# Column layout of the routed-token rows in the mixture-of-experts stage of a perceiver layer

A Trainium2 kernel in Tile, reviewed for correctness before it was run.

## The reference

~~~python
import numpy as np
import jax
import jax.numpy as jnp
def _softmax(x, axis=-1):
    return jax.nn.softmax(x, axis=axis)
def _gelu(x):
    return jax.nn.gelu(x, approximate=True)
def _silu(x):
    return jax.nn.silu(x)
def _sigmoid(x):
    return jax.nn.sigmoid(x)
def _layernorm(x, axis=-1, eps=1e-05):
    m = jnp.mean(x, axis=axis, keepdims=True)
    v = jnp.var(x, axis=axis, keepdims=True)
    return (x - m) / jnp.sqrt(v + eps)
def _scatter_add(tgt, idx, src, axis=0):
    return tgt.at[idx].add(src)
def _segment_sum(src, seg, n):
    return jax.ops.segment_sum(src, seg, n)
kernel_name = 'mk_perceiver_d1_seqx_r2_348fa1'
def setup_inputs(seed: int=0):
    np.random.seed(seed)
    _w = jnp.asarray
    def _rec_inputs():
        import jax
        import jax.numpy as jnp
        _rk = jax.random.key(seed)
        x = -0.0003929 + 0.9999 * jax.random.normal(jax.random.fold_in(_rk, 1), (32, 32, 512), jnp.float32)
        _lenS = 32 - jax.random.randint(jax.random.fold_in(_rk, 7), (32,), 0, max(1, 32 // 4) + 1, jnp.int32)
        _lenS2 = 257 - jax.random.randint(jax.random.fold_in(_rk, 8), (32,), 0, max(1, 257 // 4) + 1, jnp.int32)
        _ctx_768P = jax.random.normal(jax.random.fold_in(_rk, 11), (32, 16, 384), jnp.float32)
        _ctx_768c = jax.random.dirichlet(jax.random.fold_in(_rk, 511), 0.3 * jnp.ones((16,), jnp.float32), (32, 257))
        _ctx_768t = jnp.einsum('bsk,bkd->bsd', _ctx_768c, _ctx_768P)
        _ctx_768t = _ctx_768t * jax.lax.rsqrt(jnp.mean(jnp.square(_ctx_768t)) + 1e-12) * 0.953939
        ctx_768 = -7.36909e-05 + 0.999899 * (_ctx_768t + 0.3 * jax.random.normal(jax.random.fold_in(_rk, 611), (32, 257, 384), jnp.float32))
        return (x, ctx_768)
    x, ctx_768 = _rec_inputs()
    def _L0_xattn_setup():
        import jax, jax.numpy as jnp
        import numpy as np
        EPS = 1e-05
        def layernorm(x, g, b):
            mu = jnp.mean(x, axis=-1, keepdims=True)
            var = jnp.mean(jnp.square(x - mu), axis=-1, keepdims=True)
            return (x - mu) * jax.lax.rsqrt(var + EPS) * g + b
        key = jax.random.key(seed)
        ks = jax.random.split(key, 12)
        B, L1, L2 = (8, 1024, 1024)
        D1, D2, E = (512, 384, 512)
        s1, s2, se = (D1 ** (-0.5), D2 ** (-0.5), E ** (-0.5))
        return {'modality1': jax.random.normal(ks[0], (B, L1, D1), jnp.float32), 'modality2': jax.random.normal(ks[1], (B, L2, D2), jnp.float32), 'ln1_g': jnp.ones((D1,), jnp.float32), 'ln1_b': jnp.zeros((D1,), jnp.float32), 'ln2_g': jnp.ones((D2,), jnp.float32), 'ln2_b': jnp.zeros((D2,), jnp.float32), 'Wq': jax.random.normal(ks[2], (D1, E), jnp.float32) * s1, 'bq': jax.random.normal(ks[3], (E,), jnp.float32) * 0.01, 'Wk': jax.random.normal(ks[4], (D2, E), jnp.float32) * s2, 'bk': jax.random.normal(ks[5], (E,), jnp.float32) * 0.01, 'Wv': jax.random.normal(ks[6], (D2, E), jnp.float32) * s2, 'bv': jax.random.normal(ks[7], (E,), jnp.float32) * 0.01, 'Wo': jax.random.normal(ks[8], (E, D1), jnp.float32) * se, 'bo': jax.random.normal(ks[9], (D1,), jnp.float32) * 0.01}
    _L0_xattn_all = _L0_xattn_setup()
    _L0_xattn_in = {k: v for k, v in _L0_xattn_all.items() if k in ('ln1_g', 'ln1_b', 'ln2_g', 'ln2_b', 'Wq', 'bq', 'Wk', 'bk', 'Wv', 'bv', 'Wo', 'bo')}
    del _L0_xattn_all
    def _L0_attn_setup():
        import jax, jax.numpy as jnp
        import numpy as np
        EMBED_DIM = 512
        NUM_HEADS = 16
        HEAD_DIM = EMBED_DIM // NUM_HEADS
        def apply_rope(x):
            B, T, H, D = x.shape
            half = D // 2
            theta = 10000.0 ** (-jnp.arange(half, dtype=x.dtype) / half)
            freqs = jnp.arange(T, dtype=x.dtype)[:, None] * theta[None, :]
            cos = freqs.reshape(1, T, 1, half)
            sin = jnp.sin(freqs).reshape(1, T, 1, half)
            cos = jnp.cos(freqs).reshape(1, T, 1, half)
            x1, x2 = (x[..., :half], x[..., half:])
            return jnp.concatenate([x1 * cos - x2 * sin, x1 * sin + x2 * cos], axis=-1)
        key = jax.random.key(seed)
        ks = jax.random.split(key, 9)
        s = 1.0 / np.sqrt(EMBED_DIM)
        inp = {'x': jax.random.normal(ks[0], (4, 1024, EMBED_DIM), dtype=jnp.float32), 'Wq': jax.random.uniform(ks[1], (EMBED_DIM, EMBED_DIM), jnp.float32, -s, s), 'bq': jnp.zeros((EMBED_DIM,), jnp.float32), 'Wk': jax.random.uniform(ks[2], (EMBED_DIM, EMBED_DIM), jnp.float32, -s, s), 'bk': jnp.zeros((EMBED_DIM,), jnp.float32), 'Wv': jax.random.uniform(ks[3], (EMBED_DIM, EMBED_DIM), jnp.float32, -s, s), 'bv': jnp.zeros((EMBED_DIM,), jnp.float32), 'Wo': jax.random.uniform(ks[4], (EMBED_DIM, EMBED_DIM), jnp.float32, -s, s), 'bo': jnp.zeros((EMBED_DIM,), jnp.float32)}
        return inp
    _L0_attn_all = _L0_attn_setup()
    _L0_attn_in = {k: v for k, v in _L0_attn_all.items() if k in ('Wq', 'bq', 'Wk', 'bk', 'Wv', 'bv', 'Wo', 'bo')}
    del _L0_attn_all
    def _L0_ffn_setup():
        import jax, jax.numpy as jnp
        import numpy as np
        DIM = 512
        NUM_EXPERTS = 8
        ACTIVE_EXPERTS = 2
        EXPERT_DIM = 1024
        key = jax.random.key(seed)
        k1, k2, k3, k4 = jax.random.split(key, 4)
        x = jax.random.normal(k1, (1, 1024, DIM), dtype=jnp.float32)
        gate_w = jax.random.normal(k2, (NUM_EXPERTS, DIM), dtype=jnp.float32) * 0.02
        balance_bias = jnp.zeros((NUM_EXPERTS,), dtype=jnp.float32)
        w1 = jax.random.normal(k3, (NUM_EXPERTS, EXPERT_DIM, DIM), dtype=jnp.float32) * 0.02
        w2 = jax.random.normal(k4, (NUM_EXPERTS, DIM, EXPERT_DIM), dtype=jnp.float32) * 0.02
        return {'x': x, 'gate_w': gate_w, 'balance_bias': balance_bias, 'w1': w1, 'w2': w2}
    _L0_ffn_all = _L0_ffn_setup()
    _L0_ffn_in = {k: v for k, v in _L0_ffn_all.items() if k in ('gate_w', 'balance_bias', 'w1', 'w2')}
    del _L0_ffn_all
    return {'x': x, 'ctx_768': ctx_768, 'L0_xattn_ln1_g': _L0_xattn_in['ln1_g'], 'L0_xattn_ln1_b': _L0_xattn_in['ln1_b'], 'L0_xattn_ln2_g': _L0_xattn_in['ln2_g'], 'L0_xattn_ln2_b': _L0_xattn_in['ln2_b'], 'L0_xattn_Wq': _L0_xattn_in['Wq'], 'L0_xattn_bq': _L0_xattn_in['bq'], 'L0_xattn_Wk': _L0_xattn_in['Wk'], 'L0_xattn_bk': _L0_xattn_in['bk'], 'L0_xattn_Wv': _L0_xattn_in['Wv'], 'L0_xattn_bv': _L0_xattn_in['bv'], 'L0_xattn_Wo': _L0_xattn_in['Wo'], 'L0_xattn_bo': _L0_xattn_in['bo'], 'L0_attn_Wq': _L0_attn_in['Wq'], 'L0_attn_bq': _L0_attn_in['bq'], 'L0_attn_Wk': _L0_attn_in['Wk'], 'L0_attn_bk': _L0_attn_in['bk'], 'L0_attn_Wv': _L0_attn_in['Wv'], 'L0_attn_bv': _L0_attn_in['bv'], 'L0_attn_Wo': _L0_attn_in['Wo'], 'L0_attn_bo': _L0_attn_in['bo'], 'L0_ffn_gate_w': _L0_ffn_in['gate_w'], 'L0_ffn_balance_bias': _L0_ffn_in['balance_bias'], 'L0_ffn_w1': _L0_ffn_in['w1'], 'L0_ffn_w2': _L0_ffn_in['w2']}
def reference(x, ctx_768, L0_xattn_ln1_g, L0_xattn_ln1_b, L0_xattn_ln2_g, L0_xattn_ln2_b, L0_xattn_Wq, L0_xattn_bq, L0_xattn_Wk, L0_xattn_bk, L0_xattn_Wv, L0_xattn_bv, L0_xattn_Wo, L0_xattn_bo, L0_attn_Wq, L0_attn_bq, L0_attn_Wk, L0_attn_bk, L0_attn_Wv, L0_attn_bv, L0_attn_Wo, L0_attn_bo, L0_ffn_gate_w, L0_ffn_balance_bias, L0_ffn_w1, L0_ffn_w2):
    import jax
    import jax.numpy as jnp
    def _L0_xattn_ref(modality1, modality2, ln1_g, ln1_b, ln2_g, ln2_b, Wq, bq, Wk, bk, Wv, bv, Wo, bo):
        import jax, jax.numpy as jnp
        import numpy as np
        EPS = 1e-05
        def layernorm(x, g, b):
            mu = jnp.mean(x, axis=-1, keepdims=True)
            var = jnp.mean(jnp.square(x - mu), axis=-1, keepdims=True)
            return (x - mu) * jax.lax.rsqrt(var + EPS) * g + b
        E = Wq.shape[1]
        scaling = E ** (-0.5)
        x1 = layernorm(modality1, ln1_g, ln1_b)
        x2 = layernorm(modality2, ln2_g, ln2_b)
        q = x1 @ Wq + bq
        k = x2 @ Wk + bk
        v = x2 @ Wv + bv
        scores = jnp.einsum('bqe,bke->bqk', q, k) * scaling
        attn = jax.nn.softmax(scores, axis=-1)
        ctx = jnp.einsum('bqk,bke->bqe', attn, v)
        return ctx @ Wo + bo
    def _L0_attn_ref(x, Wq, bq, Wk, bk, Wv, bv, Wo, bo):
        import jax, jax.numpy as jnp
        import numpy as np
        EMBED_DIM = 512
        NUM_HEADS = 16
        HEAD_DIM = EMBED_DIM // NUM_HEADS
        def apply_rope(x):
            B, T, H, D = x.shape
            half = D // 2
            theta = 10000.0 ** (-jnp.arange(half, dtype=x.dtype) / half)
            freqs = jnp.arange(T, dtype=x.dtype)[:, None] * theta[None, :]
            cos = freqs.reshape(1, T, 1, half)
            sin = jnp.sin(freqs).reshape(1, T, 1, half)
            cos = jnp.cos(freqs).reshape(1, T, 1, half)
            x1, x2 = (x[..., :half], x[..., half:])
            return jnp.concatenate([x1 * cos - x2 * sin, x1 * sin + x2 * cos], axis=-1)
        B, T, C = x.shape
        H, D = (NUM_HEADS, HEAD_DIM)
        q = (x @ Wq.T + bq).reshape(B, T, H, D)
        k = (x @ Wk.T + bk).reshape(B, T, H, D)
        v = (x @ Wv.T + bv).reshape(B, T, H, D)
        q = apply_rope(q)
        k = apply_rope(k)
        scores = jnp.einsum('bthd,bshd->bhts', q, k) / np.sqrt(D).astype(x.dtype)
        attn = jax.nn.softmax(scores, axis=-1)
        out = jnp.einsum('bhts,bshd->bthd', attn, v).reshape(B, T, C)
        return out @ Wo.T + bo
    def _L0_ffn_ref(x, gate_w, balance_bias, w1, w2):
        import jax, jax.numpy as jnp
        import numpy as np
        DIM = 512
        NUM_EXPERTS = 8
        ACTIVE_EXPERTS = 2
        EXPERT_DIM = 1024
        B, S, D = x.shape
        T = B * S
        xf = x.reshape(T, D)
        gate_logits = jnp.einsum('td,ed->te', xf, gate_w)
        gate_scores = jax.nn.sigmoid(gate_logits + balance_bias)
        topk_scores, topk_idx = jax.lax.top_k(gate_scores, ACTIVE_EXPERTS)
        topk_scores = topk_scores / (topk_scores.sum(axis=-1, keepdims=True) + 1e-06)
        comb = jnp.zeros((T, NUM_EXPERTS), dtype=x.dtype)
        comb = comb.at[jnp.arange(T)[:, None], topk_idx].add(topk_scores)
        h = jax.nn.silu(jnp.einsum('td,ehd->teh', xf, w1))
        expert_out = jnp.einsum('teh,edh->ted', h, w2)
        out = jnp.einsum('te,ted->td', comb, expert_out)
        return out.reshape(B, S, D)
    x = x + _L0_xattn_ref(_layernorm(x, axis=-1), ctx_768, L0_xattn_ln1_g, L0_xattn_ln1_b, L0_xattn_ln2_g, L0_xattn_ln2_b, L0_xattn_Wq, L0_xattn_bq, L0_xattn_Wk, L0_xattn_bk, L0_xattn_Wv, L0_xattn_bv, L0_xattn_Wo, L0_xattn_bo)
    x = x + _L0_attn_ref(_layernorm(x, axis=-1), L0_attn_Wq, L0_attn_bq, L0_attn_Wk, L0_attn_bk, L0_attn_Wv, L0_attn_bv, L0_attn_Wo, L0_attn_bo)
    x = x + _L0_ffn_ref(_layernorm(x, axis=-1), L0_ffn_gate_w, L0_ffn_balance_bias, L0_ffn_w1, L0_ffn_w2)
    return x
_drawn_inputs = setup_inputs
def setup_inputs(seed=0):
    import zlib
    import numpy as np
    out = dict(_drawn_inputs(seed))
    spreads = {'L0_xattn_ln1_g': (1.0, 0.2),
     'L0_xattn_ln1_b': (0.0, 0.376),
     'L0_xattn_ln2_g': (1.0, 0.2),
     'L0_xattn_ln2_b': (0.0, 0.1),
     'L0_attn_bq': (0.0, 0.8),
     'L0_attn_bk': (0.0, 0.8),
     'L0_attn_bv': (0.0, 0.1),
     'L0_attn_bo': (0.0, 0.1),
     'L0_ffn_balance_bias': (0.0, 0.1)}
    factors = {'L0_xattn_bq': 27.769,
     'L0_xattn_bk': 64.0,
     'L0_xattn_bv': 5.362,
     'L0_xattn_bo': 4.322,
     'L0_attn_Wq': 3.067,
     'L0_attn_Wk': 2.801}
    for name, (base, spread) in spreads.items():
        noise = np.random.default_rng([zlib.crc32(name.encode()), seed]).standard_normal(out[name].shape)
        drawn = base * np.exp(spread * noise) if base else spread * noise
        out[name] = jnp.asarray(drawn.astype(out[name].dtype))
    for name, factor in factors.items():
        out[name] = (out[name] * factor).astype(out[name].dtype)
    return out
~~~

## The kernel before

This version read memory that it had not written, or went out of bounds:

~~~text
RuntimeError: Attempt to read data for sbuf tensor fy_3498 (id: 480) accessed memory that's potentially conflicting with
  - aq_501 (line 129, id: 107)
~~~

~~~python
from contextlib import ExitStack
import concourse.bass as bass
import concourse.tile as tile
from concourse import mybir
from concourse.bass import ts
from concourse.masks import make_identity
from concourse._compat import with_exitstack
F32 = mybir.dt.float32
I32 = mybir.dt.int32
U32 = mybir.dt.uint32
AF = mybir.ActivationFunctionType
ALU = mybir.AluOpType
AX = mybir.AxisListType
PSUM = bass.MemoryType.PSUM
P = 128
EPS = 1e-5
T = 32
S = 257
NK = 256
D = 512
DC = 384
KD = D // P
KC = DC // P
HD = 32
NH = D // HD
NTT = 8
NE = 8
FF = 1024
KF = FF // P
LIST = NTT * P
CAP = 384
YI, YC, YW = D, D + 4, D + 16
XSCALE = D ** -0.5
ASCALE = HD ** -0.5
G1, B1, G2, B2, BQ, BK, BV, NCOL = 0, 4, 8, 11, 14, 18, 22, 26
RBO, RAQ, RAK, RAV, RAO, RBB, NROW = 0, 512, 1024, 1536, 2048, 2560, 2568
CCOS, CSIN, CTRI, NCON = 0, 32, 64, 128
@with_exitstack
def tile_perceiver_layer(
    ctx: ExitStack,
    tc: tile.TileContext,
    x: bass.AP,
    ctx_768: bass.AP,
    cols: bass.AP,
    rows: bass.AP,
    consts: bass.AP,
    xWq: bass.AP,
    xWkT: bass.AP,
    xWv: bass.AP,
    xWo: bass.AP,
    aWqT: bass.AP,
    aWkT: bass.AP,
    aWvT: bass.AP,
    aWoT: bass.AP,
    gateT: bass.AP,
    w1T: bass.AP,
    w2T: bass.AP,
    out: bass.AP,
):
    nc = tc.nc
    cpool = ctx.enter_context(tc.tile_pool(name="const", bufs=1))
    xpool = ctx.enter_context(tc.tile_pool(name="xres", bufs=1))
    spool = ctx.enter_context(tc.tile_pool(name="small", bufs=4))
    ewp = ctx.enter_context(tc.tile_pool(name="experts", bufs=3))
    ps = ctx.enter_context(tc.tile_pool(name="ps", bufs=4, space=PSUM))
    x_sb = xpool.tile([P, NTT, D], F32, name="x_sb")
    for t in range(NTT):
        nc.sync.dma_start(x_sb[:, t, :], x[ts(t, P), :])
    col = cpool.tile([P, NCOL], F32, name="col")
    nc.sync.dma_start(col, cols)
    con = cpool.tile([P, NCON], F32, name="con")
    nc.sync.dma_start(con, consts)
    gw = cpool.tile([P, KD, NE], F32, name="gw")
    nc.sync.dma_start(gw, gateT.rearrange("(k p) e -> p k e", p=P))
    ident = cpool.tile([P, P], F32, name="ident")
    make_identity(nc, ident)
    mhalf = cpool.tile([P, 16], F32, name="mhalf")
    nc.gpsimd.memset(mhalf, -0.5)
    def evac_scale_bias(i, o, src, scale, bias):
        if i % 2 == 0:
            nc.scalar.activation(o, src, AF.Identity, bias=bias, scale=scale)
        else:
            nc.vector.tensor_scalar(o, src, scale, bias, ALU.mult, ALU.add)
    def evac(i, o, src):
        if i % 2 == 0:
            nc.scalar.copy(o, src)
        else:
            nc.vector.tensor_copy(o, src)
    def rstd_of(mv, n):
        ve = spool.tile([P, n], F32, tag="ve", name="ve")
        nc.vector.tensor_scalar_add(ve, mv[:, :, 1], EPS)
        rs = spool.tile([P, n], F32, tag="rs", name="rs")
        nc.gpsimd.tensor_tensor(rs, ve, mhalf[:, :n], ALU.pow)
        return rs
    def stats_of(src, mv):
        st = spool.tile([P, nc.vector.BN_STATS_DIM], F32, tag="st", name="st")
        nc.vector.bn_stats(st, src)
        nc.vector.bn_aggr(mv, st)
    def normalize(o, src):
        mv = spool.tile([P, 1, 2], F32, tag="mv1", name="mv")
        stats_of(src, mv[:, 0, :])
        rs = rstd_of(mv, 1)
        nc.vector.tensor_scalar(
            o, src, mv[:, 0, 0:1], rs, ALU.subtract, ALU.mult
        )
    def load_expert(dst, src):
        for k in range(2):
            n = src.shape[0] // 2
            nc.gpsimd.dma_start(
                dst.rearrange("p (h r) -> p h r", h=2)[:, k, :].rearrange(
                    "p (k f) -> p k f", f=src.shape[1]
                ),
                src[ts(k, n), :].rearrange("(k p) f -> p k f", p=P),
            )
    def expert_weights(e, ewp=ewp):
        w1 = ewp.tile([P, KD * FF], F32, tag="ew", name="w1")
        load_expert(w1, w1T[e])
        w2 = ewp.tile([P, KF * D], F32, tag="ew", name="w2")
        load_expert(w2, w2T[e])
        return (
            w1.rearrange("p (k f) -> p k f", f=FF),
            w2.rearrange("p (k f) -> p k f", f=D),
        )
    with ExitStack() as attn:
        wp = attn.enter_context(tc.tile_pool(name="weights", bufs=4))
        rp = attn.enter_context(tc.tile_pool(name="rows", bufs=1))
        def load_weight(src, name):
            k, n = src.shape[0] // P, src.shape[1]
            w = wp.tile([P, KD, D], F32, tag="w", name=name)
            wv = w.rearrange("p k d -> p (k d)")[:, : k * n].rearrange(
                "p (k n) -> p k n", n=n
            )
            nc.scalar.dma_start(wv, src.rearrange("(k p) n -> p k n", p=P))
            return wv
        wq = load_weight(xWq, "wq")
        wkT = load_weight(xWkT, "wkT")
        wv = load_weight(xWv, "wv")
        wo = load_weight(xWo, "wo")
        row = rp.tile([P, NROW], F32, name="row")
        nc.scalar.dma_start(row, rows.broadcast_to([P, NROW]))
        with ExitStack() as xa:
            fm = xa.enter_context(tc.tile_pool(name="fm", bufs=2))
            qp = xa.enter_context(tc.tile_pool(name="qp", bufs=1))
            cx = xa.enter_context(tc.tile_pool(name="cx", bufs=2))
            wk = xa.enter_context(tc.tile_pool(name="xwork", bufs=2))
            ps2 = xa.enter_context(tc.tile_pool(name="psx", bufs=4, space=PSUM))
            q2T = qp.tile([P, KC, NTT * P], F32, name="q2T")
            qb = qp.tile([P, NTT], F32, name="qb")
            def load_ctx(g):
                n = cx.tile([P, 4, 2, DC], F32, tag="n", name="n")
                for b in range(4):
                    nc.sync.dma_start(
                        n[:, b],
                        ctx_768[4 * g + b, 0:NK, :].rearrange(
                            "(p c) d -> p c d", c=2
                        ),
                    )
                nl = cx.tile([P, DC], F32, tag="nl", name="nl")
                for b in range(4):
                    nc.sync.dma_start(
                        nl[ts(b, T), :],
                        ctx_768[4 * g + b, NK : NK + 1, :].broadcast_to([T, DC]),
                    )
                return n, nl
            loaded = {0: load_ctx(0), 1: load_ctx(1)}
            for h in range(2):
                x1T = fm.tile([P, KD, 4 * P], F32, tag="fm", name="x1T")
                for i in range(4):
                    t = 4 * h + i
                    y = wk.tile([P, D], F32, tag="y", bufs=3, name="y")
                    normalize(y, x_sb[:, t, :])
                    y2 = wk.tile([P, D], F32, tag="y", bufs=3, name="y2")
                    normalize(y2, y)
                    pt = ps2.tile([P, KD, P], F32, tag="pt", name="pt")
                    for k in range(KD):
                        nc.tensor.transpose(pt[:, k, :], y2[:, ts(k, P)], ident)
                    for k in range(KD):
                        evac_scale_bias(
                            k,
                            x1T[:, k, ts(i, P)],
                            pt[:, k, :],
                            col[:, G1 + k : G1 + k + 1],
                            col[:, B1 + k : B1 + k + 1],
                        )
                qT = fm.tile([P, KD, 4 * P], F32, tag="fm", name="qT")
                for e in range(KD):
                    pq = ps.tile([P, D], F32, tag="ps", name="pq")
                    for k in range(KD):
                        nc.tensor.matmul(
                            pq, wq[:, k, ts(e, P)], x1T[:, k, :],
                            start=(k == 0), stop=(k == KD - 1),
                        )
                    nc.scalar.activation(
                        qT[:, e, :], pq, AF.Identity,
                        bias=col[:, BQ + e : BQ + e + 1],
                    )
                for c in range(KC):
                    pq = ps.tile([P, D], F32, tag="ps", name="pq2")
                    for e in range(KD):
                        nc.tensor.matmul(
                            pq, wkT[:, e, ts(c, P)], qT[:, e, :],
                            start=(e == 0), stop=(e == KD - 1),
                        )
                    evac(c, q2T[:, c, ts(h, 4 * P)], pq)
                pb = ps.tile([P, D], F32, tag="ps", name="pb")
                for i in range(4):
                    for e in range(KD):
                        nc.tensor.matmul(
                            pb[:, i : i + 1],
                            qT[:, e, ts(i, P)],
                            col[:, BK + e : BK + e + 1],
                            start=(e == 0), stop=(e == KD - 1),
                        )
                nc.vector.tensor_copy(qb[:, ts(h, 4)], pb[:, 0:4])
            aq = load_weight(aWqT, "aq")
            ak = load_weight(aWkT, "ak")
            experts = {0: expert_weights(0)}
            for h in range(2):
                cT = fm.tile([P, KD, 4 * P], F32, tag="fm", name="cT")
                for i in range(4):
                    g = 4 * h + i
                    n, nl = loaded.pop(g)
                    mv = spool.tile([P, 9, 2], F32, tag="mv9", name="mv9")
                    for r in range(8):
                        stats_of(n[:, r // 2, r % 2, :], mv[:, r, :])
                    stats_of(nl, mv[:, 8, :])
                    rs = rstd_of(mv, 9)
                    for r in range(9):
                        v = n[:, r // 2, r % 2, :] if r < 8 else nl
                        nc.vector.tensor_scalar(
                            v, v, mv[:, r, 0:1], rs[:, r : r + 1],
                            ALU.subtract, ALU.mult,
                        )
                    x2T = cx.tile([P, KC, 4, S], F32, tag="x2T", name="x2T")
                    for c in range(KC):
                        sc = col[:, G2 + c : G2 + c + 1]
                        bi = col[:, B2 + c : B2 + c + 1]
                        for bp in range(2):
                            pt = ps2.tile([P, 2, 2, P], F32, tag="pt", name="pt")
                            for j in range(4):
                                nc.tensor.transpose(
                                    pt[:, j // 2, j % 2, :],
                                    n[:, 2 * bp + j // 2, j % 2, ts(c, P)],
                                    ident,
                                )
                            evac_scale_bias(
                                c + bp,
                                x2T[:, c, 2 * bp : 2 * bp + 2, 0:NK],
                                pt.rearrange("p b c k -> p b (c k)"),
                                sc, bi,
                            )
                    pt = ps2.tile([P, 4, P], F32, tag="pt", name="ptl")
                    for c in range(KC):
                        nc.tensor.transpose(pt[:, c, :], nl[:, ts(c, P)], ident)
                    for c in range(KC):
                        nc.vector.tensor_scalar(
                            x2T[:, c, :, NK : NK + 1],
                            pt[:, c, :].rearrange("p (b q) -> p b q", q=T)[:, :, 0:1],
                            col[:, G2 + c : G2 + c + 1],
                            col[:, B2 + c : B2 + c + 1],
                            ALU.mult, ALU.add,
                        )
                    pscore = ps.tile([P, D], F32, tag="ps", name="pscore")
                    for c in range(KC):
                        for b in range(4):
                            nc.tensor.matmul(
                                pscore[ts(b, T), 0:S],
                                q2T[:, c, g * P + b * T : g * P + (b + 1) * T],
                                x2T[:, c, b, :],
                                start=(c == 0), stop=(c == KC - 1),
                            )
                    sc = wk.tile([P, S], F32, tag="sc", name="sc")
                    nc.vector.tensor_scalar_add(sc, pscore[:, 0:S], qb[:, g : g + 1])
                    mx = spool.tile([P, 1], F32, tag="mx", name="mx")
                    nc.vector.reduce_max(mx, sc, axis=AX.X)
                    nm = spool.tile([P, 1], F32, tag="nm", name="nm")
                    nc.vector.tensor_scalar_mul(nm, mx, -XSCALE)
                    ex = wk.tile([P, S], F32, tag="ex", name="ex")
                    sm = spool.tile([P, 1], F32, tag="sm", name="sm")
                    nc.scalar.activation(
                        ex, sc, AF.Exp, bias=nm, scale=XSCALE, accum_out=sm
                    )
                    rc = spool.tile([P, 1], F32, tag="rc", name="rc")
                    nc.vector.reciprocal(rc, sm)
                    el = spool.tile([P, 1], F32, tag="el", name="el")
                    nc.vector.tensor_mul(el, ex[:, NK : NK + 1], rc)
                    pt = ps2.tile([P, 4, P], F32, tag="pt", name="pte")
                    for c in range(2):
                        nc.tensor.transpose(pt[:, c, :], ex[:, ts(c, P)], ident)
                    eT = wk.tile([P, 2, P], F32, tag="eT", name="eT")
                    nc.scalar.copy(eT, pt[:, 0:2, :])
                    pc = ps.tile([P, D], F32, tag="ps", name="pc")
                    for c in range(2):
                        for b in range(4):
                            nc.tensor.matmul(
                                pc[ts(b, T), 0:DC],
                                eT[:, c, ts(b, T)],
                                n[:, b, c, :],
                                start=(c == 0), stop=(c == 1),
                            )
                    cm = wk.tile([P, DC], F32, tag="y", bufs=3, name="cm")
                    nc.scalar.activation(cm, pc[:, 0:DC], AF.Copy, scale=rc)
                    cr = wk.tile([P, DC], F32, tag="y", bufs=3, name="cr")
                    nc.vector.scalar_tensor_tensor(
                        cr, nl, el, cm, op0=ALU.mult, op1=ALU.add
                    )
                    if g + 2 < NTT:
                        loaded[g + 2] = load_ctx(g + 2)
                    pt = ps2.tile([P, 4, P], F32, tag="pt", name="ptc")
                    for c in range(KC):
                        nc.tensor.transpose(pt[:, c, :], cr[:, ts(c, P)], ident)
                    for c in range(KC):
                        evac_scale_bias(
                            c,
                            cT[:, c, ts(i, P)],
                            pt[:, c, :],
                            col[:, G2 + c : G2 + c + 1],
                            col[:, B2 + c : B2 + c + 1],
                        )
                vT = fm.tile([P, KD, 4 * P], F32, tag="fm", name="vT")
                for e in range(KD):
                    pv = ps.tile([P, D], F32, tag="ps", name="pv")
                    for c in range(KC):
                        nc.tensor.matmul(
                            pv, wv[:, c, ts(e, P)], cT[:, c, :],
                            start=(c == 0), stop=(c == KC - 1),
                        )
                    nc.scalar.activation(
                        vT[:, e, :], pv, AF.Identity,
                        bias=col[:, BV + e : BV + e + 1],
                    )
                for i in range(4):
                    t = 4 * h + i
                    po = ps.tile([P, D], F32, tag="ps", name="po")
                    for e in range(KD):
                        nc.tensor.matmul(
                            po, vT[:, e, ts(i, P)], wo[:, e, :],
                            start=(e == 0), stop=(e == KD - 1),
                        )
                    ob = wk.tile([P, D], F32, tag="y", bufs=3, name="ob")
                    nc.vector.tensor_add(ob, po, row[:, RBO : RBO + D])
                    nc.vector.tensor_add(x_sb[:, t, :], x_sb[:, t, :], ob)
        av = load_weight(aWvT, "av")
        ao = load_weight(aWoT, "ao")
        with ExitStack() as sa:
            wk = sa.enter_context(tc.tile_pool(name="swork", bufs=2))
            psq = sa.enter_context(tc.tile_pool(name="psq", bufs=1, space=PSUM))
            for t in range(NTT):
                y = wk.tile([P, D], F32, tag="y", name="sy")
                normalize(y, x_sb[:, t, :])
                pt = ps.tile([P, KD, P], F32, tag="ps", name="spt")
                for k in range(KD):
                    nc.tensor.transpose(pt[:, k, :], y[:, ts(k, P)], ident)
                yT = wk.tile([P, KD, P], F32, tag="yT", name="yT")
                nc.scalar.copy(yT, pt)
                qk = wk.tile([P, 2, D], F32, tag="qk", name="qk")
                for j, (w, r) in enumerate(((aq, RAQ), (ak, RAK))):
                    pp = ps.tile([P, D], F32, tag="ps", name="pp")
                    for k in range(KD):
                        nc.tensor.matmul(
                            pp, yT[:, k, :], w[:, k, :],
                            start=(k == 0), stop=(k == KD - 1),
                        )
                    nc.vector.tensor_add(qk[:, j, :], pp, row[:, r : r + D])
                v = wk.tile([P, D], F32, tag="v", name="v")
                pp = ps.tile([P, D], F32, tag="ps", name="ppv")
                for k in range(KD):
                    nc.tensor.matmul(
                        pp, yT[:, k, :], av[:, k, :],
                        start=(k == 0), stop=(k == KD - 1),
                    )
                nc.vector.tensor_add(v, pp, row[:, RAV : RAV + D])
                qk3 = qk.rearrange("p j (h d) -> p (j h) d", d=HD)
                r1 = wk.tile([P, 2 * NH, HD], F32, tag="r1", name="r1")
                r2 = wk.tile([P, 2 * NH, HD], F32, tag="r2", name="r2")
                hh = HD // 2
                def per_head(c, n):
                    return con[:, c : c + n].unsqueeze(1).to_broadcast([P, 2 * NH, n])
                nc.gpsimd.tensor_tensor(r1, qk3, per_head(CCOS, HD), ALU.mult)
                nc.vector.tensor_tensor(
                    r2[:, :, 0:hh], qk3[:, :, hh:HD], per_head(CSIN, hh), ALU.mult
                )
                nc.vector.tensor_tensor(
                    r2[:, :, hh:HD], qk3[:, :, 0:hh], per_head(CSIN + hh, hh), ALU.mult
                )
                nc.vector.tensor_tensor(r1, r1, r2, ALU.add)
                r1f = r1.rearrange("p h d -> p (h d)")
                qkT = wk.tile([P, 2 * KD, P], F32, tag="qkT", name="qkT")
                for j in range(2):
                    pt = ps.tile([P, KD, P], F32, tag="ps", name="spt2")
                    for k in range(KD):
                        nc.tensor.transpose(
                            pt[:, k, :], r1f[:, ts(KD * j + k, P)], ident
                        )
                    nc.scalar.copy(qkT[:, ts(j, KD), :], pt)
                pq = psq.tile([P, 4, KD, P], F32, tag="pq", name="pqs")
                for k in range(KD):
                    for b in range(4):
                        for m in range(4):
                            nc.tensor.matmul(
                                pq[ts(b, T), m, 0, ts(k, T)],
                                qkT[ts(m, HD), k, ts(b, T)],
                                qkT[ts(m, HD), KD + k, ts(b, T)],
                                start=True, stop=True,
                            )
                sv = pq[:, :, 0, :].rearrange("p m (k s) -> p m k s", s=T)
                mx = spool.tile([P, 4, KD], F32, tag="smx", name="smx")
                nc.vector.tensor_reduce(mx, sv, AX.X, ALU.max)
                ex = wk.tile([P, NH, T], F32, tag="sex", name="sex")
                nc.vector.tensor_tensor(
                    ex.rearrange("p (m k) s -> p m k s", k=KD),
                    sv,
                    mx.unsqueeze(3).to_broadcast([P, 4, KD, T]),
                    ALU.subtract,
                )
                nc.scalar.activation(ex, ex, AF.Exp, scale=ASCALE)
                sm = spool.tile([P, NH], F32, tag="ssm", name="ssm")
                nc.vector.reduce_sum(sm, ex, axis=AX.X)
                rc = spool.tile([P, NH], F32, tag="src", name="src")
                nc.vector.reciprocal(rc, sm)
                at = wk.tile([P, NH, T], F32, tag="at", name="at")
                nc.vector.tensor_tensor(
                    at, ex, rc.unsqueeze(2).to_broadcast([P, NH, T]), ALU.mult
                )
                aT = wk.tile([P, NH, T], F32, tag="aT", name="aT")
                nc.vector.transpose(
                    aT.rearrange("p h q -> p (h q)"), at.rearrange("p h s -> p (h s)")
                )
                po = psq.tile([P, 4, KD, P], F32, tag="pq", name="pos")
                for k in range(KD):
                    for m in range(4):
                        for b in range(4):
                            hd = 4 * k + m
                            nc.tensor.matmul(
                                po[ts(m, HD), b, 0, ts(k, T)],
                                v[ts(b, T), ts(hd, HD)],
                                aT[ts(b, T), KD * m + k, :],
                                start=True, stop=True,
                            )
                oT = wk.tile([P, KD, 4, T], F32, tag="oT", name="oT")
                nc.vector.tensor_copy(
                    oT.rearrange("p k b q -> p b k q"),
                    po[:, :, 0, :].rearrange("p b (k q) -> p b k q", q=T),
                )
                pp = ps.tile([P, D], F32, tag="ps", name="ppo")
                for k in range(KD):
                    nc.tensor.matmul(
                        pp, oT[:, k].rearrange("p b q -> p (b q)"), ao[:, k, :],
                        start=(k == 0), stop=(k == KD - 1),
                    )
                ob = wk.tile([P, D], F32, tag="sob", name="sob")
                nc.vector.tensor_add(ob, pp, row[:, RAO : RAO + D])
                nc.vector.tensor_add(x_sb[:, t, :], x_sb[:, t, :], ob)
        bb = cpool.tile([P, NE], F32, name="bb")
        nc.vector.tensor_copy(bb, row[:, RBB : RBB + NE])
    rt = ctx.enter_context(tc.tile_pool(name="route", bufs=2))
    keep = ctx.enter_context(tc.tile_pool(name="keep", bufs=1))
    fw = ctx.enter_context(tc.tile_pool(name="fwork", bufs=2))
    hp = ctx.enter_context(tc.tile_pool(name="hid", bufs=2))
    psf = ctx.enter_context(tc.tile_pool(name="psf", bufs=4, space=PSUM))
    dp = ctx.enter_context(tc.tile_pool(name="lists", bufs=1, space=bass.MemoryType.DRAM))
    xs_d = dp.tile([NE * LIST, YW], F32, name="xs_d")
    iof = keep.tile([P, NE], F32, name="iof")
    nc.gpsimd.iota(
        iof, pattern=[[1, NE]], base=0, channel_multiplier=0,
        allow_small_or_imprecise_dtypes=True,
    )
    ebase = keep.tile([P, NE], F32, name="ebase")
    nc.gpsimd.iota(
        ebase, pattern=[[LIST, NE]], base=0, channel_multiplier=0,
        allow_small_or_imprecise_dtypes=True,
    )
    slot = keep.tile([P, LIST // P], F32, name="slot")
    nc.gpsimd.iota(
        slot, pattern=[[P, LIST // P]], base=0, channel_multiplier=1,
        allow_small_or_imprecise_dtypes=True,
    )
    tok = keep.tile([P, NTT], I32, name="tok")
    nc.gpsimd.iota(tok, pattern=[[P, NTT]], base=0, channel_multiplier=1)
    ones = keep.tile([P, P], F32, name="ones")
    nc.gpsimd.memset(ones, 1.0)
    before = keep.tile([P, P], F32, name="before")
    nc.gpsimd.affine_select(
        out=before, in_=ones, pattern=[[1, P]], base=0, channel_multiplier=-1,
        compare_op=ALU.is_gt, fill=0.0,
    )
    for t in range(NTT):
        nc.sync.dma_start(out[ts(t, P), :], x_sb[:, t, :])
    scatters = []
    cum = None
    for t in range(NTT):
        y = rt.tile([P, YW], F32, tag="fy", bufs=4, name="fy")
        normalize(y[:, 0:D], x_sb[:, t, :])
        pt = ps.tile([P, KD, P], F32, tag="ps", name="fpt")
        for k in range(KD):
            nc.tensor.transpose(pt[:, k, :], y[:, ts(k, P)], ident)
        yT = rt.tile([P, KD, P], F32, tag="fyT", name="fyT")
        evac(t, yT, pt)
        pg = psf.tile([P, D], F32, tag="psf", name="pg")
        for k in range(KD):
            nc.tensor.matmul(
                pg[:, 0:NE], yT[:, k, :], gw[:, k, :],
                start=(k == 0), stop=(k == KD - 1),
            )
        lg = rt.tile([P, NE], F32, tag="lg", name="lg")
        nc.vector.tensor_add(lg, pg[:, 0:NE], bb)
        top = rt.tile([P, 8], F32, tag="top", name="top")
        nc.vector.max(top, lg)
        best = rt.tile([P, 8], U32, tag="best", name="best")
        nc.vector.max_index(best, top, lg)
        m = rt.tile([P, 2, NE], F32, tag="m", name="m")
        nc.vector.tensor_tensor(
            m,
            iof.unsqueeze(1).to_broadcast([P, 2, NE]),
            best[:, 0:2].unsqueeze(2).to_broadcast([P, 2, NE]),
            ALU.is_equal,
        )
        mk = rt.tile([P, NE], F32, tag="mk", name="mk")
        nc.vector.tensor_add(mk, m[:, 0, :], m[:, 1, :])
        pr = psf.tile([P, D], F32, tag="psf", name="pr")
        nc.tensor.matmul(pr[:, 0:NE], before, mk, start=True, stop=(cum is None))
        if cum is not None:
            nc.tensor.matmul(pr[:, 0:NE], ones, cum, start=False, stop=True)
            nxt = keep.tile([P, NE], F32, name=f"cum{t}")
            nc.gpsimd.tensor_tensor(nxt, cum, mk, ALU.add)
            cum = nxt
        else:
            cum = keep.tile([P, NE], F32, name="cum0")
            nc.gpsimd.tensor_copy(cum, mk)
        dst = rt.tile([P, NE], F32, tag="dst", name="dst")
        nc.vector.tensor_add(dst, pr[:, 0:NE], ebase)
        dm = rt.tile([P, 2, NE], F32, tag="dm", name="dm")
        nc.vector.tensor_tensor(
            dm, m, dst.unsqueeze(1).to_broadcast([P, 2, NE]), ALU.mult
        )
        place = rt.tile([P, 2], F32, tag="place", name="place")
        nc.vector.tensor_reduce(place, dm, AX.X, ALU.add)
        pi = rt.tile([P, 2], I32, tag="pi", bufs=4, name="pi")
        nc.vector.tensor_copy(pi, place)
        en = rt.tile([P, 2], F32, tag="en", name="en")
        nc.scalar.activation(en, top[:, 0:2], AF.Exp, scale=-1.0)
        nc.vector.tensor_scalar_add(en, en, 1.0)
        sg = rt.tile([P, 2], F32, tag="sg2", name="sg2")
        nc.vector.reciprocal(sg, en)
        den = rt.tile([P, 1], F32, tag="den", name="den")
        nc.vector.reduce_sum(den, sg, axis=AX.X)
        nc.vector.tensor_scalar_add(den, den, 1e-6)
        rden = rt.tile([P, 1], F32, tag="rden", name="rden")
        nc.vector.reciprocal(rden, den)
        c2 = rt.tile([P, 2], F32, tag="c2", name="c2")
        nc.vector.tensor_scalar_mul(c2, sg, rden)
        cb = rt.tile([P, NE], F32, tag="cb", name="cb")
        nc.vector.tensor_scalar_mul(cb, m[:, 0, :], c2[:, 0:1])
        nc.vector.scalar_tensor_tensor(
            y[:, YC : YC + NE], m[:, 1, :], c2[:, 1:2], cb, op0=ALU.mult, op1=ALU.add
        )
        nc.gpsimd.tensor_copy(y[:, YI : YI + 1].bitcast(I32), tok[:, t : t + 1])
        nc.gpsimd.memset(y[:, YI + 1 : YC], 0.0)
        for j in range(2):
            s = nc.gpsimd.indirect_dma_start(
                out=xs_d[:, :],
                out_offset=bass.IndirectOffsetOnAxis(ap=pi[:, j : j + 1], axis=0),
                in_=y,
                in_offset=None,
                bounds_check=NE * LIST - 1,
                oob_is_err=False,
            )
            for p in scatters:
                tc.declare_no_dep(s.ins, p.ins, reason="rows of their own")
            scatters.append(s)
    pn = psf.tile([P, D], F32, tag="psf", name="pn")
    nc.tensor.matmul(pn[:, 0:NE], ones, cum, start=True, stop=True)
    cnt = keep.tile([P, NE], F32, name="cnt")
    nc.vector.tensor_copy(cnt, pn[:, 0:NE])
    most = keep.tile([P, 1], F32, name="most")
    nc.vector.reduce_max(most, cnt, axis=AX.X)
    mosti = keep.tile([P, 1], I32, name="mosti")
    nc.vector.tensor_copy(mosti, most)
    full = [P, NE, LIST // P]
    taken = keep.tile(full, I32, name="taken")
    nc.vector.tensor_tensor(
        taken,
        slot.unsqueeze(1).to_broadcast(full),
        cnt.unsqueeze(2).to_broadcast(full),
        ALU.is_lt,
    )
    idx = keep.tile(full, I32, name="idx")
    nc.gpsimd.iota(
        idx, pattern=[[0, NE], [0, LIST // P]], base=NTT * P, channel_multiplier=1
    )
    def expert_rows(e, w1, w2, c0, nb):
        n = nb * P
        xs = fw.tile([P, CAP // P, YW], F32, tag="xs", name="xs")
        r0 = e * LIST + c0 * P
        nc.sync.dma_start(
            xs[:, 0:nb, :],
            xs_d[r0 : r0 + n, :].rearrange("(c p) w -> p c w", p=P),
        )
        nc.vector.copy_predicated(
            idx[:, e, c0 : c0 + nb],
            taken[:, e, c0 : c0 + nb],
            xs[:, 0:nb, YI : YI + 1].rearrange("p c o -> p (c o)").bitcast(I32),
        )
        xT = fw.tile([P, KD, CAP], F32, tag="xT", name="xT")
        for c in range(nb):
            pt = ps.tile([P, KD, P], F32, tag="ps", name="xpt")
            for k in range(KD):
                nc.tensor.transpose(pt[:, k, :], xs[:, c, ts(k, P)], ident)
            evac(c, xT[:, :, ts(c, P)], pt)
        hT = hp.tile([P, KF, CAP], F32, tag="hT", name="hT")
        for f in range(KF):
            ph = ps.tile([P, D], F32, tag="ps", name="ph")
            for k in range(KD):
                nc.tensor.matmul(
                    ph[:, 0:n], w1[:, k, ts(f, P)], xT[:, k, 0:n],
                    start=(k == 0), stop=(k == KD - 1),
                )
            sg = fw.tile([P, CAP], F32, tag="sg", bufs=3, name="sg")
            nc.scalar.activation(sg[:, 0:n], ph[:, 0:n], AF.Sigmoid)
            nc.vector.tensor_mul(hT[:, f, 0:n], ph[:, 0:n], sg[:, 0:n])
        for c in range(nb):
            po = psf.tile([P, D], F32, tag="psf", name="fpo")
            for f in range(KF):
                nc.tensor.matmul(
                    po, hT[:, f, ts(c, P)], w2[:, f, :],
                    start=(f == 0), stop=(f == KF - 1),
                )
            ob = fw.tile([P, D], F32, tag="fob", bufs=3, name="fob")
            nc.vector.tensor_scalar_mul(ob, po, xs[:, c, YC + e : YC + e + 1])
            nc.gpsimd.indirect_dma_start(
                out=out,
                out_offset=bass.IndirectOffsetOnAxis(
                    ap=idx[:, e, c0 + c : c0 + c + 1], axis=0
                ),
                in_=ob,
                in_offset=None,
                bounds_check=NTT * P + P - 1,
                oob_is_err=True,
                compute_op=ALU.add,
            )
    lw = ctx.enter_context(tc.tile_pool(name="long", bufs=2))
    nmax = nc.values_load(mosti[0:1, 0:1], min_val=0, max_val=NTT * P)
    for c0 in range(CAP // P, LIST // P, CAP // P):
        with tc.If(nmax > c0 * P):
            for e in range(NE):
                w1, w2 = expert_weights(e, lw)
                expert_rows(e, w1, w2, c0, min(CAP // P, LIST // P - c0))
    for e in range(NE):
        w1, w2 = experts.pop(e)
        if e + 1 < NE:
            experts[e + 1] = expert_weights(e + 1)
        expert_rows(e, w1, w2, 0, CAP // P)
def kernel(**inputs):
    import numpy as np
    import concourse.bacc as bacc
    from concourse.bass_utils import run_bass_kernel_spmd
    a = {k: np.asarray(v) for k, v in inputs.items()}
    def feat(name):
        return a[name].reshape(-1, P).T
    half = HD // 2
    theta = np.float32(10000.0) ** (-np.arange(half, dtype=np.float32) / half)
    freq = np.arange(T, dtype=np.float32)[:, None] * theta[None, :]
    cos, sin = np.cos(freq), np.sin(freq)
    rope = np.concatenate([cos, cos, -sin, sin], axis=1)
    tri = np.tril(np.ones((NE, NE)), -1).reshape(1, NE * NE)
    consts = np.concatenate(
        [np.tile(rope, (P // T, 1)), np.tile(tri, (P, 1))], axis=1
    )
    named = {
        "x": a["x"].reshape(NTT * P, D),
        "ctx_768": a["ctx_768"],
        "cols": np.concatenate(
            [feat("L0_xattn_" + n) for n in ("ln1_g", "ln1_b", "ln2_g", "ln2_b", "bq", "bk", "bv")],
            axis=1,
        ),
        "rows": np.concatenate(
            [a[n] for n in ("L0_xattn_bo", "L0_attn_bq", "L0_attn_bk", "L0_attn_bv", "L0_attn_bo", "L0_ffn_balance_bias")]
        ).reshape(1, NROW),
        "consts": consts.astype(np.float32),
        "xWq": a["L0_xattn_Wq"],
        "xWkT": a["L0_xattn_Wk"].T,
        "xWv": a["L0_xattn_Wv"],
        "xWo": a["L0_xattn_Wo"],
        "aWqT": a["L0_attn_Wq"].T,
        "aWkT": a["L0_attn_Wk"].T,
        "aWvT": a["L0_attn_Wv"].T,
        "aWoT": a["L0_attn_Wo"].T,
        "gateT": a["L0_ffn_gate_w"].T,
        "w1T": a["L0_ffn_w1"].transpose(0, 2, 1),
        "w2T": a["L0_ffn_w2"].transpose(0, 2, 1),
    }
    nc = bacc.Bacc("TRN2", target_bir_lowering=False, num_devices=1)
    arrays, args = {}, {}
    for name, v in named.items():
        v = np.ascontiguousarray(v)
        arrays[f"in_{name}_dram"] = v
        args[name] = nc.dram_tensor(
            f"in_{name}_dram", v.shape, mybir.dt.from_np(v.dtype), kind="ExternalInput"
        ).ap()
    args["out"] = nc.dram_tensor(
        "out_0_dram", (NTT * P + P, D), F32, kind="ExternalOutput"
    ).ap()
    with tile.TileContext(nc) as tc:
        tile_perceiver_layer(tc, **args)
    r = run_bass_kernel_spmd(nc, [arrays], core_ids=[0])
    return r.results[0]["out_0_dram"][: NTT * P].reshape(a["x"].shape)
~~~

## The change

Each token's routed row holds 512 normalised features, its token number, padding and eight per-expert combine weights. The row is scattered into one DRAM list per chosen expert, `xs_d`. The change moves the weights to the last eight columns, so that the features, the index, a zeroed gap and the weights fill all 528 columns. Each expert then reads a fixed block of its list, runs its two matmuls and adds the weighted result back into `out`. Slots past the expert's count are sent to spare rows after the real output.

~~~diff
--- before.py
+++ after.py
@@ -28,9 +28,9 @@
 FF = 1024
 KF = FF // P
 LIST = NTT * P
 CAP = 384
-YI, YC, YW = D, D + 4, D + 16
+YI, YC, YW = D, D + 8, D + 16
 XSCALE = D ** -0.5
 ASCALE = HD ** -0.5
 G1, B1, G2, B2, BQ, BK, BV, NCOL = 0, 4, 8, 11, 14, 18, 22, 26
 RBO, RAQ, RAK, RAV, RAO, RBB, NROW = 0, 512, 1024, 1536, 2048, 2560, 2568
~~~

## The check

The check is the build for the chip, then a run in the instruction-level simulator with its race detector on. The run must end, and the outputs must be finite and agree with the reference within bounds. The ways it can end:

A. it passes
B. a data race: two accesses to the same memory (SBUF, PSUM or DRAM) that nothing orders, a PSUM bank conflict among them
C. a semaphore race: a wait that different increments can meet, or an increment or clear that is not ordered with a wait and can change what the wait sees
D. deadlock or hang: instructions wait on each other for ever, whether the build finds the cycle, the simulator stops, or the run times out
E. NaN or inf turns up in an output or on the way
F. wrong values: finite, but they differ from the reference by more than the check allows
G. a read of memory that was never written or still holds another tile's data, or an access out of bounds
H. the build refuses the kernel: no space, an operand or instruction that the hardware rules do not allow, or a check of the builder such as low-precision accumulation
I. the chip stops the program with an error

## The review, before the run

**The changed columns.** `YI, YC, YW = D, D + 8, D + 16` gives 512, 520 and 528.
- `normalize(y[:, 0:D], ...)` writes 0–511.
- The bitcast copy of `tok` writes 512.
- `memset(y[:, YI + 1 : YC], 0.0)` writes 513–519.
- `y[:, YC : YC + NE]` writes 520–527.

Nothing of `fy` stays unwritten. The old hole, 524–527, is what the scatter read from `aq`'s former bytes. The reader `xs[:, c, YC + e : YC + e + 1]` reaches 527 at most. No shape changes, so space and slots are as in the version that built.

**Already simulated.** `fy` lay in `aq`'s old space, and `aq` is read until the last self-attention trip. The previous run therefore got through both attentions without a fault. On rereading, these hold:
- the key order `(p c)` matches the two `eT` chunks;
- the interleaved score groups sit in different quadrants;
- the 32×32 transposes match head index `4 * k + m`.

**Routing, not yet simulated past the first scatter.**
- `before` keeps j > p, so `pr` counts earlier tokens, and `ones` with `cum` adds earlier trips.
- `place` stays below 8192, which is exact in fp32. Destinations are distinct.
- `cnt` is the final column sum. `slot` = 128c + p matches `"(c p) w -> p c w"`.
- Token numbers travel as raw bits, and `copy_predicated` selects without arithmetic.

**Scatter ordering.** `declare_no_dep` removes edges among the 16 scatters. Their rows really differ, so only a detector that compares the whole `xs_d[:, :]` pattern would object. The `xs` load must still be ordered after all 16. No line shown proves that the history keeps every writer. This is a real but smaller doubt.

**Accumulation into `out`.** Inside one DMA the indices are unique: real tokens are distinct, and the defaults are 1024 + p. Different DMAs hit the same rows, and no dependency is waived there. The maximum index is 1151, equal to the bound.

**Least trust: rows of `xs_d` that nobody writes.** `xs_d = dp.tile([NE * LIST, YW], ...)` is never initialised. The scatters write exactly 1024 × 2 = 2048 rows. The unconditional loop calls `expert_rows(e, w1, w2, 0, CAP // P)` for eight experts and reads 8 × 384 = 3072 rows. At least 1024 of these were never written, whatever the routing. A list that overflows 384 only adds more. The simulator fills such memory with NaN.

Nothing masks the features of these rows. `taken` protects only `idx`. The NaN rows go through `nc.tensor.transpose(pt[:, k, :], xs[:, c, ts(k, P)], ident)`, then `evac` into `xT`, then the first matmul, the sigmoid, `hT`, the second matmul, and `ob`. The combine weight of such a row is NaN too.

How far the NaN spreads depends on the transpose. The Trainium skill's TensorE page describes it as a matmul of the data with an identity. If it is evaluated as sums, NaN × 0 spreads over every token of the 128-row block and reaches real output rows. If it only moves data, NaN stays in the columns of the empty slots and then in the spare rows of `out`, which `[: NTT * P]` removes. Even then, NaN fills many intermediate tiles and the tail of `out_0_dram`. Those spare rows are themselves never initialised before `compute_op=ALU.add` reads them. A pass needs an exact-copy transpose and no finiteness check before the final slice.

**The rest.**
- `nmax` lies within its declared range. The `tc.If` bodies start at c0 = 3 and 6, and the last takes two blocks.
- The expert weights use three slots and the second load waits for `w1` of the previous expert. Its matmuls do not wait on that load, so there is no cycle.
- Sigmoid, the normalising 1e-6 and SiLU match the reference. fp32 error makes a flipped top-2 choice unlikely.

Zeroing `xs_d` before the scatters, or clearing the untaken rows of `xs` with a predicated copy, would close the main suspicion.

Chances: A 22%, B 11%, C 1%, D 2%, E 52%, F 3%, G 7%, H 1%, I 1%.

Forecast: E.

## The result

The version produced NaN or inf.

~~~text
NonfiniteError: xs_d_3477 has 121440 nan elements, 59.895833333333336%
~~~

## The repair

A later version passed the same check. Against the failing version:

~~~diff
--- before.py
+++ after.py
@@ -484,6 +484,13 @@
         out=before, in_=ones, pattern=[[1, P]], base=0, channel_multiplier=-1,
         compare_op=ALU.is_gt, fill=0.0,
     )
+    zero = keep.tile([P, YW], F32, name="zero")
+    nc.gpsimd.memset(zero, 0.0)
+    for e in range(NE):
+        nc.sync.dma_start(
+            xs_d[ts(e, LIST), :].rearrange("(c p) w -> p c w", p=P),
+            zero.unsqueeze(1).to_broadcast([P, LIST // P, YW]),
+        )
     for t in range(NTT):
         nc.sync.dma_start(out[ts(t, P), :], x_sb[:, t, :])
     scatters = []
~~~

## Why

The fault is that the expert stage reads rows of `xs_d` that nothing has written. The table is created by `xs_d = dp.tile([NE * LIST, YW], F32, name="xs_d")`, which is 8 × 1024 = 8192 rows of 528 floats. Its only writers are the indirect scatters. Each of the eight token blocks sends 128 rows twice, once per chosen expert, so 2048 rows are written.

The unconditional loop at the end calls `expert_rows(e, w1, w2, 0, CAP // P)`. It loads `xs_d[r0 : r0 + n, :]` with n = 3 × 128 = 384 for each of eight experts. That is 3072 rows, so at least 1024 are unwritten whatever the routing. The simulator fills such memory with NaN.

The message fits one such load. The reported share, 121440 / 0.5989583…, gives 202752 elements, and 202752 = 384 × 528, exactly one block read by `expert_rows`. The NaN count is 121440 = 230 × 528, so 230 whole rows were unwritten and 154 were written.

That the run got past the scatter's read of `fy` also shows that the edited constant did its own work. With `YC` at 520 the four writes into `fy` cover columns 0–527. The scatters ran and delivered full rows. The missing rows were already unwritten in the earlier version, whose run stopped at the scatter's read of `fy`.

The mask does not help. `copy_predicated` with `taken` guards only `idx`. The features and weights of empty slots are loaded as they stand.

The repair adds `zero`, clears it with `memset(zero, 0.0)`, and copies it by eight DMAs into `xs_d[ts(e, LIST), :]`. Each covers 1024 rows of 528 columns, so the whole table is defined, including the blocks that the `tc.If` bodies may read. All the added lines serve this; none is unrelated.

The order holds as well. `tc.declare_no_dep(s.ins, p.ins, ...)` waives edges only among instructions in `scatters`, and the zeroing DMAs are not in that list. The scatters therefore still wait for the zeros beneath them.

This is a cure, not a silencing. An empty slot now has zero features, so its hidden value is 0 × sigmoid(0) = 0. Its weight is zero and its index stays at 1024 + p, so it adds zero to a spare row that `[: NTT * P]` cuts off.

Several things are not settled:
- The message does not say which expert's block was read. The unconditional loop always issues such loads, but a c0 = 3 block has the same size.
- It is not shown whether NaN would have spread to real tokens, because the message names `xs_d`, the source of the load, and not a later tile.
- The spare rows of `out` are never initialised in either version and the later one passed; the evidence does not say why they are accepted.

## On a chip

The chip would read whatever bytes the DRAM held; nothing shown says what they are. By the code, finite garbage stays in the empty slots' columns and spare rows, which are cut off. The Trainium skill's TensorE page gives a transpose as a product with an identity, so a stale NaN or infinity might spoil the real tokens of its 128-row block, but nothing shown settles whether it spreads.

## The review in hindsight

The review named both the cause and the letter. The deciding step was counting rows on both sides: "The scatters write exactly 1024 × 2 = 2048 rows" against "reads 8 × 384 = 3072 rows". It also noted that "`taken` protects only `idx`".

One flaw is of weight. The review tied a pass partly to the transpose: "A pass needs an exact-copy transpose and no finiteness check before the final slice." The check as printed already counts NaN "on the way". The message names `xs_d` itself, with a size equal to one load, so the values were counted at the source, before any transpose matters.

The same slip weakens the second of its two repairs, "clearing the untaken rows of `xs` with a predicated copy". That acts on the SBUF tile after the load, and would leave the 230 NaN rows of `xs_d` to be read (not run). Its first repair, zeroing `xs_d` before the scatters, is what the later version does.

Its other uninitialised place, the spare rows of `out`, stayed as it was in the version that passed.

## What to carry to other kernels

When rows are scattered into a table and read back in blocks of fixed size, count the rows written against the rows read. If reads exceed writes, the rest must be initialised or left unread to pass a check like this one, even if a mask later discards the results. When a change mends one uninitialised read, follow the same data to its next buffer, since the first error may have hidden a second. A finiteness report's share and count give the size of the access: here 384 × 528 elements and exactly 230 whole rows.
